# A change to a kernel

A Trainium2 kernel in raw Bass. Each change is traced through the code before it is run; then its result is given, and at the end why.

## The inputs

The reference program's inputs, by name, type and shape:

~~~text
x: float32 [16, 128, 1024]
ctx_4096: float32 [16, 128, 1024]
g_xattn: float32 [2]
g_ffn: float32 [2]
L0_ffn_base_W: float32 [1024, 1024]
L0_ffn_base_b: float32 [1024]
L0_ffn_router_W: float32 [15, 1024]
L0_ffn_router_b: float32 [15]
L0_ffn_A: float32 [8, 16, 1024]
L0_ffn_B: float32 [8, 1024, 16]
L0_ffn_expert_map: int32 [15]
L1_ffn_W: float32 [1024, 1024]
L1_ffn_b: float32 [1024]
L1_ffn_A: float32 [8, 1024, 16]
L1_ffn_B: float32 [8, 16, 1024]
L1_ffn_p_scores: float32 [8]
~~~

## The kernel

This version passes the check below. Parts that the changes do not touch are left out, as marked.

~~~python
import numpy as np
import concourse.bass as bass
from concourse import mybir
from contextlib import ExitStack
FP = mybir.dt.float32
FR = mybir.dt.float32r
ALU = mybir.AluOpType
ACT = mybir.ActivationFunctionType
AX = mybir.AxisListType
B, L, D = 16, 128, 1024
P = 128
KT = D // P
HALF = 512
E, R = 8, 16
ER = E * R
NR = 2 * E - 1
AR = ER + NR + 1
TOPK = int(2 * np.log(L))
assert TOPK == 9
LN_EPS, EPS, C_CLAMP, LORA_SCALE = 1e-5, 1e-6, 0.5, 2.0
NEG, NEG_TEST = -3.0e38, -1.0e38
(F_CYC, F_CYC_V, F_NEG, F_NEG_V, I_CORR_A, I_CORR_B, I_CYC_A, I_CYC_B, I_NEG_A, I_NEG_B, LAST_ROW,
# ... lines 23 to 46 left out
    def __init__(self, eng, sem, per):
        self.eng, self.sem, self.per = eng, sem, per
    def begin(self, b):
        self.base, self.n = b * self.per, 0
    def add(self, ins):
        self.n += 1
        ins.then_inc(self.sem, 1)
    def wait(self):
        self.eng.wait_ge(self.sem, self.base + self.n)
    def end(self):
        assert self.n == self.per, (self.n, self.per)
def exact3(nc, out, stat, mov, start, stop):
    nc.tensor.matmul(out, stat[1], mov[0], start=start, stop=False)
    nc.tensor.matmul(out, stat[0], mov[1], start=False, stop=False)
    return nc.tensor.matmul(out, stat[0], mov[0], start=False, stop=stop)
def correlation_and_routed_ffn(nc, x, ctx_in, g_x, g_f, w_t, bias, ar_t, rb, b_t, emap, consts, x2_dram):
    ctx = ExitStack()
    with ctx:
        def sb(name, shape, dt=FP):
            return ctx.enter_context(nc.sbuf_tensor(name, shape, dt))
        def pb(name, cols):
            return ctx.enter_context(nc.psum_tensor(name, [P, cols], FP))
        def sem(name):
            return ctx.enter_context(nc.semaphore(name))
# ... lines 71 to 143 left out
        SPLITS = [(w_t[k], D, wh[:, k, :], wl[:, k, :]) for k in range(KT)]
# ... lines 145 to 147 left out
        def staged(n):
            cols = SPLITS[n][1]
            v = stage[n % 2][:, 0:cols]
            return v if cols == D else v.rearrange("p (k a) -> p k a", a=AR)
        block = ctx.enter_context(nc.Block())
        def whole_loop(eng, first, body, last):
            first()
            with eng.Fori(0, (B - 2) // 2) as p:
                for s in (1, 2):
                    body(p * 2 + s, s % 2, p + (s // 2))
            body(B - 1, (B - 1) % 2, (B - 1) // 2)
            last()
        @block.sync
        def _(sp):
            sp.dma_start(cst[:, :, :], consts).then_inc(consts_in, 16)
            sp.dma_start(gates[:, 0:1], g_x[0:1].partition_broadcast(P)).then_inc(gates_in, 16)
            sp.dma_start(gates[:, 1:2], g_f[0:1].partition_broadcast(P)).then_inc(gates_in, 16)
            for s in range(2):
                sp.dma_start(cs[s][:, :], ctx_in[s]).then_inc(c_in[s], 16)
                sp.dma_start(xs[s][:, :], x[s]).then_inc(x_in[s], 16)
            sp.dma_start(gbias[:, :], bias.partition_broadcast(P)).then_inc(gbias_in, 16)
            sp.dma_start(rbb[:, :], rb.partition_broadcast(P)).then_inc(small_in, 16)
            sp.dma_start(mapi[:, :], emap.partition_broadcast(P)).then_inc(small_in, 16)
            for n in range(2):
                sp.dma_start(staged(n), SPLITS[n][0]).then_inc(stage_in[n], 16)
            def swaps(b):
                for src, dst, made, swap in ((kc, kcs, kc_sb, swap_c), (kn, kns, kn_sb, swap_n)):
                    sp.wait_ge(made, b + 1)
                    sp.dma_start(dst[0:P // 2, :], src[P // 2:P, :]).then_inc(swap, 16)
                    sp.dma_start(dst[P // 2:P, :], src[0:P // 2, :]).then_inc(swap, 16)
            def body(b, s, half):
                swaps(b)
                sp.wait_ge(x2_ready, b)
                sp.dma_start(x2_dram[b - 1], x2[:, :]).then_inc(x2_out, 16)
            def reload(b, s):
                sp.wait_ge(out_mm, b + 1)
                sp.dma_start(cs[s][:, :], ctx_in[b + 2]).then_inc(c_in[s], 16)
                sp.wait_ge(x1_ready, b + 1)
                sp.dma_start(xs[s][:, :], x[b + 2]).then_inc(x_in[s], 16)
            swaps(0)
            for n in range(2, len(SPLITS)):
                sp.wait_ge(stage_hi, n - 1)
                sp.wait_ge(stage_lo, n - 1)
                sp.dma_start(staged(n), SPLITS[n][0]).then_inc(stage_in[n % 2], 16)
            reload(0, 0)
            with sp.Fori(0, (B - 4) // 2) as p:
                for s in (1, 2):
                    body(p * 2 + s, s % 2, None)
                    reload(p * 2 + s, s % 2)
            body(B - 3, 1, None)
            reload(B - 3, 1)
            body(B - 2, 0, None)
            body(B - 1, 1, None)
            sp.wait_ge(x2_ready, B)
            sp.dma_start(x2_dram[B - 1], x2[:, :]).then_inc(x2_out, 16)
            sp.wait_ge(x2_out, 16 * B)
        @block.gpsimd
        def _(pool):
            chl, chf = Chain(pool, pool_l, 1), Chain(pool, pool_f, 1)
            nc.gpsimd.memset(pows[:, :], -0.5).then_inc(pow_ready, 1)
            def rstd(mv, rs, made, ready, ch, b):
                ch.begin(b)
                pool.wait_ge(made, b + 1)
                pool.nop(nofuse=True)
                ch.add(nc.gpsimd.tensor_scalar(rs[:, :], mv[:, 1:2], LN_EPS, None, ALU.add))
                ch.wait()
                nc.gpsimd.tensor_tensor(rs[:, :], rs[:, :], pows[:, :], ALU.pow).then_inc(ready, 1)
                ch.end()
            def l0(b):
                pool.wait_ge(mask_ready, b + 1)
                pool.wait_ge(e_done, b + 1)
                nc.gpsimd.tensor_tensor(wm[:, :], wm[:, :], ew[:, :], ALU.mult).then_inc(w_ready, 1)
            def x1_bias(b, s):
                pool.wait_ge(x1_ready, b + 1)
                pool.wait_ge(gb_ready, 1)
                if not (isinstance(b, int) and b == 0):
                    pool.wait_ge(x2_ready, b)
                nc.gpsimd.tensor_tensor(x1b[:, :], x1[s][:, :], gbias[:, :], ALU.add).then_inc(x1b_ready, 1)
            pool.wait_ge(pow_ready, 1)
            rstd(mv0, rs0, mv0_ready, rs0_ready, chl, 0)
            l0(0)
            rstd(mv0, rs0, mv0_ready, rs0_ready, chl, 1)
            with pool.Fori(0, (B - 2) // 2) as p:
                for s in (1, 2):
                    b = p * 2 + s
                    rstd(mv1, rs1, mv1_ready, rs1_ready, chf, b - 1)
                    x1_bias(b - 1, (s - 1) % 2)
                    l0(b)
                    rstd(mv0, rs0, mv0_ready, rs0_ready, chl, b + 1)
            for b in (B - 1, B):
                rstd(mv1, rs1, mv1_ready, rs1_ready, chf, b - 1)
                x1_bias(b - 1, (b - 1) % 2)
                if b < B:
                    l0(b)
        @block.scalar
        def _(act):
            def setup():
                act.wait_ge(gates_in, 32)
                nc.scalar.activation(tg[:, :], gates[:, :], ACT.Tanh).then_inc(tanh_done, 1)
            def split_weights():
                for n, (_, _, hi, _) in enumerate(SPLITS):
                    act.wait_ge(stage_in[n % 2], 16 * (n // 2 + 1))
                    nc.scalar.activation(hi, staged(n), ACT.Copy).then_inc(stage_hi, 1)
# ... lines 251 to 271 left out
            def wt_out(b):
                act.wait_ge(wt_mm, b + 1)
                nc.scalar.activation(wts[:, :], ps_x[:, :], ACT.Copy).then_inc(wt_sb, 1)
            def yt_out(b):
                act.wait_ge(yt_mm, b + 1)
                if not (isinstance(b, int) and b == 0):
                    act.wait_ge(main_mm, b)
                nc.scalar.activation(yh[:, :, :], ps_x[:, :].rearrange("p (k t) -> p k t", t=P),
                                     ACT.Copy).then_inc(yt_hi, 1)
            def router_exp(b):
                act.wait_ge(lm_ready, b + 1)
                nc.scalar.activation(pe_[:, :], lg[:, :], ACT.Exp, bias=nlm[:, 0:1],
                                     accum_out=psum_[:, 0:1]).then_inc(pexp, 1)
            def ht_out(b):
                act.wait_ge(ht_mm, b + 1)
                if not (isinstance(b, int) and b == 0):
                    act.wait_ge(lora_mm, b)
                nc.scalar.activation(hth[:, :], ps_t[:, 0:P], ACT.Copy).then_inc(ht_hi, 1)
            def first():
                setup()
                k_out(0)
                corr_exp(0)
                wt_out(0)
                split_weights()
            def body(b, s, half):
                k_out(b)
                yt_out(b - 1)
                corr_exp(b)
                wt_out(b)
                router_exp(b - 1)
                ht_out(b - 1)
            def last():
                yt_out(B - 1)
                router_exp(B - 1)
                ht_out(B - 1)
# ... lines 307 to 312 left out
                def step(ins):
                    n[0] += 1
                    ins.then_inc(setup_dve, 1)
# ... lines 316 to 325 left out
            def split_weights():
                for n, (_, _, hi, lo) in enumerate(SPLITS):
                    dve.wait_ge(stage_hi, n + 1)
                    nc.vector.tensor_tensor(lo, staged(n), hi.bitcast(FP), ALU.subtract).then_inc(stage_lo, 1)
            def stats(src, mv, ready, ch):
                for h in range(2):
                    ch.add(nc.vector.bn_stats(bn[:, h, :], src[:, h * HALF:(h + 1) * HALF]))
                ch.wait()
                dve.nop(nofuse=True)
                nc.vector.bn_aggr(mv[:, :], bn[:, :, :]).then_inc(ready, 1)
# ... lines 336 to 353 left out
            def yt_low(b):
                dve.wait_ge(yt_hi, b + 1)
                nc.vector.tensor_tensor(yl[:, :, :], ps_x[:, :].rearrange("p (k t) -> p k t", t=P),
                                        yh[:, :, :].bitcast(FP), ALU.subtract).then_inc(yt_lo, 1)
            def products(b):
                dve.wait_ge(q_mm, b + 1)
                dve.wait_ge(kc_sb, b + 1)
                if not (isinstance(b, int) and b == 0):
                    dve.wait_ge(out_mm, b)
                chl.add(nc.vector.tensor_tensor(pa[:, :], ps_y[:, :], kc[:, :], ALU.mult))
                dve.wait_ge(swap_c, 32 * (b + 1))
                nc.vector.tensor_tensor(pbm[:, :], ps_y[:, :], kcs[:, :], ALU.mult).then_inc(prod_ab, 1)
# ... lines 366 to 450 left out
            def ht_low(b):
                dve.wait_ge(ht_hi, b + 1)
                nc.vector.tensor_tensor(htl[:, :], ps_t[:, 0:P], hth[:, :].bitcast(FP),
                                        ALU.subtract).then_inc(ht_lo, 1)
# ... lines 455 to 462 left out
            def first():
                setup()
                ln_x(0, 0, 0)
                products(0)
                top_lags(0)
                split_weights()
                conv(0, 0)
                ln_x(1, 1, 0)
# ... lines 471 to 483 left out
            def last():
                ln_x1(B - 1, (B - 1) % 2)
                yt_low(B - 1)
                router(B - 1)
                ht_low(B - 1)
                x2_out_step(B - 1)
# ... lines 490 to 498 left out
            def cols(h):
                return slice(h * HALF, (h + 1) * HALF)
            def transform(out, mat, data, done):
                for h in range(2):
                    ins = nc.tensor.matmul(out[:, cols(h)], cst[:, mat, :], data[:, cols(h)], start=True, stop=True)
                ins.then_inc(done, 1)
# ... lines 505 to 515 left out
            def correlate(b):
                pe.wait_ge(prod_ab, b + 1)
                for g in range(KT):
                    blk = slice(g * P, (g + 1) * P)
                    nc.tensor.matmul(ps_y[:, blk], pa[:, blk], cst[:, I_CORR_A, :], start=True, stop=False)
                    ins = nc.tensor.matmul(ps_y[:, blk], pbm[:, blk], cst[:, I_CORR_B, :], start=False, stop=True)
                ins.then_inc(corr_mm, 1)
            def weights_back(b):
                pe.wait_ge(w_ready, b + 1)
                for g in range(KT):
                    blk = slice(g * P, (g + 1) * P)
                    ins = nc.tensor.transpose(ps_x[:, blk], wm[:, blk], cst[:, IDENT, :])
                ins.then_inc(wt_mm, 1)
# ... lines 529 to 541 left out
            def transpose_y(b):
                pe.wait_ge(y_ready, b + 1)
                for g in range(KT):
                    blk = slice(g * P, (g + 1) * P)
                    ins = nc.tensor.transpose(ps_x[:, blk], y[:, blk], cst[:, IDENT, :])
                ins.then_inc(yt_mm, 1)
# ... lines 548 to 559 left out
            def transpose_h(b):
                pe.wait_ge(hw_ready, b + 1)
                nc.tensor.transpose(ps_t[:, 0:P], hw[:, :], cst[:, IDENT, :]).then_inc(ht_mm, 1)
            def lora(b):
                pe.wait_ge(ht_lo, b + 1)
                for h in range(2):
                    ins = exact3(nc, ps_f[:, cols(h)], (hth[:, :], htl[:, :]), (bh[:, cols(h)], bl[:, cols(h)]),
                                 False, True)
                ins.then_inc(lora_mm, 1)
            def first():
                pe.wait_ge(consts_in, 16)
                forward(0, 0, 0)
                pe.wait_ge(kn_sb, 1)
                correlate(0)
                weights_back(0)
                convolve(0, 0)
            def body(b, s, half):
                forward(b, s, half)
                pe.wait_ge(kn_sb, b + 1)
                transpose_y(b - 1)
                correlate(b)
                ffn_main(b - 1)
                weights_back(b)
                transpose_h(b - 1)
                lora(b - 1)
                convolve(b, s)
            def last():
                pe.wait_ge(wn_prod, B)
                transpose_y(B - 1)
                ffn_main(B - 1)
                transpose_h(B - 1)
                lora(B - 1)
            whole_loop(pe, first, body, last)
def attention_and_clamped_ffn(nc, ctx_in, ctx_t, g_x, g_f, w_t, bias, a_t, b_t, pscores, consts, x2_dram, out):
    ctx = ExitStack()
    with ctx:
        def sb(name, shape, dt=FP):
            return ctx.enter_context(nc.sbuf_tensor(name, shape, dt))
        def pb(name, cols):
            return ctx.enter_context(nc.psum_tensor(name, [P, cols], FP))
        def sem(name):
            return ctx.enter_context(nc.semaphore(name))
        TILES = D // P
        GT = 2
        GROUPS = TILES // GT
        GC = GT * P
        ident = sb("ident2", [P, P])
        wh, wl = sb("w1_hi", [P, KT, D], FR), sb("w1_lo", [P, KT, D], FR)
        ah, al = sb("a1_hi", [P, KT, ER], FR), sb("a1_lo", [P, KT, ER], FR)
        bh, bl = sb("b1_hi", [P, D], FR), sb("b1_lo", [P, D], FR)
        zbias = sb("z_bias", [P, D])
        pbc = sb("p_scores_b", [P, E])
        gates, tg = sb("gates2", [P, 2]), sb("tanh_gates2", [P, 2])
        pow_n, pow_p = sb("minus_half", [P, 1]), sb("plus_half", [P, 2])
        x2 = [sb(f"x2in_{s}", [P, D]) for s in range(2)]
        c = sb("ctx_stage", [P, D])
        q = sb("ln_out", [P, D])
        ch = [sb(f"c_hi_{s}", [P, D], FR) for s in range(2)]
        cl = [sb(f"c_lo_{s}", [P, D], FR) for s in range(2)]
        qh = [sb(f"q_hi_{s}", [P, D], FR) for s in range(2)]
        ql = [sb(f"q_lo_{s}", [P, D], FR) for s in range(2)]
        vh, vl = sb("v_t_hi", [P, KT, P], FR), sb("v_t_lo", [P, KT, P], FR)
        pr = [sb(f"probs_{s}", [P, D]) for s in range(2)]
        pth = [sb(f"probs_t_hi_{s}", [P, KT, GC], FR) for s in range(2)]
        ptl = [sb(f"probs_t_lo_{s}", [P, KT, GC], FR) for s in range(2)]
        nmx = sb("neg_row_max", [P, TILES])
        rsum = sb("row_sum", [P, TILES])
        rinv = sb("row_inv", [P, TILES])
        x3 = [sb(f"x3_{s}", [P, D]) for s in range(2)]
        z = sb("z", [P, D])
        yh, yl = sb("y_t_hi", [P, KT, P], FR), sb("y_t_lo", [P, KT, P], FR)
        bn = sb("bn2", [P, 2, 6])
        mv2, mv3 = sb("mean_var_x2", [P, 2]), sb("mean_var_x3", [P, 2])
        rs2, rs3 = sb("rstd_x2", [P, 1]), sb("rstd_x3", [P, 1])
        us = sb("u_scaled", [P, ER])
        uth, utl = sb("u_t_hi", [P, P], FR), sb("u_t_lo", [P, P], FR)
        nrm = sb("square_sums", [P, 4])
        nrt = sb("norm_roots", [P, 2])
        gam = sb("gamma", [P, 1])
        x4 = sb("x4", [P, D])
        ps_s = [pb(f"ps_s{s}", D) for s in range(2)]
        ps_t = [pb(f"ps_t{s}", HALF) for s in range(2)]
        ps_o = pb("ps_o", HALF)
        ps_f = pb("ps_f2", HALF)
        const_in, gates_in, small_in = sem("const2_in"), sem("gates2_in"), sem("small2_in")
        x2_in = [sem("x2_in0"), sem("x2_in1")]
        c_in, ct_in = sem("c2_in"), sem("ct2_in")
        stage_in = [sem("stage2_in0"), sem("stage2_in1")]
        stage_hi, stage_lo = sem("stage2_hi"), sem("stage2_lo")
        tanh_done, pow_ready, out_done = sem("tanh2_done"), sem("pow2_ready"), sem("out_done")
        mv2_r, mv3_r, rs2_r, rs3_r = sem("mv2_r"), sem("mv3_r"), sem("rs2_r"), sem("rs3_r")
        q_r, q_hi, q_lo = sem("q2_r"), sem("q2_hi"), sem("q2_lo")
        c_hi, c_lo, v_hi, v_lo = sem("c2_hi"), sem("c2_lo"), sem("v2_hi"), sem("v2_lo")
        s_mm, t_mm, av_mm = sem("s_mm"), sem("t_mm"), sem("av_mm")
        yt_mm, z_mm, u_mm, ut_mm, m_mm = sem("yt2_mm"), sem("z_mm"), sem("u_mm"), sem("ut_mm"), sem("m_mm")
        max_r, exp_r, inv_r, prob_r = sem("max_r"), sem("exp_r"), sem("inv_r"), sem("prob_r")
        t_hi, t_lo, x3_r = sem("t_hi"), sem("t_lo"), sem("x3_r")
        y_r, yt_hi, yt_lo = sem("y2_r"), sem("yt2_hi"), sem("yt2_lo")
        u_r, ut_hi, ut_lo = sem("u_r"), sem("ut_hi"), sem("ut_lo")
        m_sb, sq_m, z_r, sq_z, root_r, zm_r, x4_r = (sem("m_sb"), sem("sq_m"), sem("z_r"), sem("sq_z"),
                                                     sem("root_r"), sem("z_plus_m"), sem("x4_r"))
        dve_q, dve_y, dve_g = sem("dve_q"), sem("dve_y"), sem("dve_g")
        pool_q, pool_y, pool_n = sem("pool_q"), sem("pool_y"), sem("pool_n")
        stage = [x4, z]
        SPLITS = [(w_t[k], wh[:, k, :], wl[:, k, :]) for k in range(KT)]
        SPLITS += [(b_t, bh[:, :], bl[:, :]), (a_t, ah[:, :, :].rearrange("p k a -> p (k a)"),
                                               al[:, :, :].rearrange("p k a -> p (k a)"))]
        block = ctx.enter_context(nc.Block())
        def fixed(b, below):
            return isinstance(b, int) and b < below
        def cols(h):
            return slice(h * HALF, (h + 1) * HALF)
        def all_batches(eng, batch):
            batch(0, 0, 0, False, False, True)
            batch(1, 1, 1, True, False, True)
            with eng.Fori(0, (B - 4) // 2) as p:
                for s in (0, 1):
                    batch(p * 2 + (s + 2), s, p + (s + 1), True, True, True)
            batch(B - 2, 0, (B - 1) // 2, True, True, True)
            batch(B - 1, 1, B // 2, True, True, False)
        @block.sync
        def _(sp):
            sp.dma_start(x2[0][:, :], x2_dram[0]).then_inc(x2_in[0], 16)
            sp.dma_start(c[:, :], ctx_in[0]).then_inc(c_in, 16)
            sp.dma_start(gates[:, 0:1], g_x[1:2].partition_broadcast(P)).then_inc(gates_in, 16)
            sp.dma_start(gates[:, 1:2], g_f[1:2].partition_broadcast(P)).then_inc(gates_in, 16)
            sp.dma_start(ident[:, :], consts[:, IDENT, :]).then_inc(const_in, 16)
            sp.dma_start(x2[1][:, :], x2_dram[1]).then_inc(x2_in[1], 16)
            for n in range(2):
                sp.dma_start(stage[n][:, :], SPLITS[n][0]).then_inc(stage_in[n], 16)
            sp.dma_start(zbias[:, :], bias.partition_broadcast(P)).then_inc(small_in, 16)
            sp.dma_start(pbc[:, :], pscores.partition_broadcast(P)).then_inc(small_in, 16)
            def load_ctx_t(b):
                sp.wait_ge(c_lo, b + 1)
                sp.dma_start(c[:, :].rearrange("p (k c) -> p k c", c=P), ctx_t[b]).then_inc(ct_in, 16)
            def load_ctx(b):
                sp.wait_ge(v_lo, b)
                sp.dma_start(c[:, :], ctx_in[b]).then_inc(c_in, 16)
            def load_x2(b, s):
                sp.wait_ge(x3_r, GROUPS * (b - 1))
                sp.dma_start(x2[s][:, :], x2_dram[b]).then_inc(x2_in[s], 16)
            def store(b):
                sp.wait_ge(x4_r, b + 1)
                sp.dma_start(out[b], x4[:, :]).then_inc(out_done, 16)
            load_ctx_t(0)
            for n in range(2, len(SPLITS)):
                if n == 6:
                    load_ctx(1)
                    load_ctx_t(1)
                sp.wait_ge(stage_hi, n - 1)
                sp.wait_ge(stage_lo, n - 1)
                sp.dma_start(stage[n % 2][:, :], SPLITS[n][0]).then_inc(stage_in[n % 2], 16)
            def batch(b, s, half_next, ffn, fin, more):
                if fin:
                    store(b - 2)
                if ffn and more:
                    load_x2(b + 1, 1 - s)
                    load_ctx(b + 1)
                    load_ctx_t(b + 1)
            all_batches(sp, batch)
            store(B - 2)
            store(B - 1)
            sp.wait_ge(out_done, 16 * B)
        @block.gpsimd
        def _(pool):
            chq, chy, chn = Chain(pool, pool_q, 2), Chain(pool, pool_y, 1), Chain(pool, pool_n, 1)
            nc.gpsimd.memset(pow_n[:, :], -0.5).then_inc(pow_ready, 1)
            nc.gpsimd.memset(pow_p[:, :], 0.5).then_inc(pow_ready, 1)
            pool.wait_ge(pow_ready, 2)
            def rstd_x2(b):
                chq.begin(b)
                pool.wait_ge(mv2_r, b + 1)
                pool.nop(nofuse=True)
                chq.add(nc.gpsimd.tensor_scalar(rs2[:, :], mv2[:, 1:2], LN_EPS, None, ALU.add))
                chq.wait()
                chq.add(nc.gpsimd.tensor_tensor(rs2[:, :], rs2[:, :], pow_n[:, :], ALU.pow))
                chq.wait()
                pool.nop(nofuse=True)
                nc.gpsimd.tensor_scalar(rs2[:, :], rs2[:, :], float(L) ** -0.5, None, ALU.mult).then_inc(rs2_r, 1)
                chq.end()
            def low_parts(b, s):
                pool.wait_ge(q_hi, b + 1)
                nc.gpsimd.tensor_tensor(ql[s][:, :], q[:, :], qh[s][:, :].bitcast(FP), ALU.subtract).then_inc(q_lo, 1)
                pool.wait_ge(c_hi, b + 1)
                nc.gpsimd.tensor_tensor(cl[s][:, :], c[:, :], ch[s][:, :].bitcast(FP),
                                        ALU.subtract).then_inc(c_lo, 1)
            def v_low(b):
                pool.wait_ge(v_hi, b + 1)
                nc.gpsimd.tensor_tensor(vl[:, :, :], c[:, :].rearrange("p (k c) -> p k c", c=P),
                                        vh[:, :, :].bitcast(FP), ALU.subtract).then_inc(v_lo, 1)
            def normalise(b, n):
                pool.wait_ge(inv_r, TILES * b + n + 1)
                pool.nop(nofuse=True)
                nc.gpsimd.tensor_scalar(pr[n % 2][:, :], pr[n % 2][:, :], rinv[:, n:n + 1], tg[:, 0:1],
                                        ALU.mult, ALU.mult).then_inc(prob_r, 1)
            def rstd_x3(b):
                chy.begin(b)
                pool.wait_ge(mv3_r, b + 1)
                pool.nop(nofuse=True)
                chy.add(nc.gpsimd.tensor_scalar(rs3[:, :], mv3[:, 1:2], LN_EPS, None, ALU.add))
                chy.wait()
                nc.gpsimd.tensor_tensor(rs3[:, :], rs3[:, :], pow_n[:, :], ALU.pow).then_inc(rs3_r, 1)
                chy.end()
            def roots(b):
                chn.begin(b)
                pool.wait_ge(sq_z, 2 * (b + 1))
                pool.wait_ge(sq_m, 2 * (b + 1))
                chn.add(nc.gpsimd.tensor_tensor(nrt[:, :], nrm[:, 0:2], nrm[:, 2:4], ALU.add))
                chn.wait()
                nc.gpsimd.tensor_tensor(nrt[:, :], nrt[:, :], pow_p[:, :], ALU.pow).then_inc(root_r, 1)
                chn.end()
            def batch(b, s, half_next, ffn, fin, more):
                for n in range(TILES - 1):
                    if n == 0 and fin:
                        roots(b - 2)
                    if n == 2:
                        v_low(b)
                        if ffn:
                            rstd_x3(b - 1)
                    if n == 4 and more:
                        rstd_x2(b + 1)
                    normalise(b, n + 1)
                    if n == 4 and more:
                        low_parts(b + 1, 1 - s)
                if more:
                    normalise(b + 1, 0)
            rstd_x2(0)
            low_parts(0, 0)
            pool.wait_ge(tanh_done, 1)
            normalise(0, 0)
            all_batches(pool, batch)
            roots(B - 2)
            rstd_x3(B - 1)
            roots(B - 1)
        @block.scalar
        def _(act):
            def high_parts(b, s):
                act.wait_ge(q_r, b + 1)
                if not fixed(b, 2):
                    act.wait_ge(s_mm, TILES * (b - 1))
                nc.scalar.activation(qh[s][:, :], q[:, :], ACT.Copy).then_inc(q_hi, 1)
                act.wait_ge(c_in, 16 * (b + 1))
                nc.scalar.activation(ch[s][:, :], c[:, :], ACT.Copy).then_inc(c_hi, 1)
            def v_high(b):
                act.wait_ge(ct_in, 16 * (b + 1))
                if not fixed(b, 1):
                    act.wait_ge(av_mm, GROUPS * b)
                nc.scalar.activation(vh[:, :, :], c[:, :].rearrange("p (k c) -> p k c", c=P),
                                     ACT.Copy).then_inc(v_hi, 1)
            def exps(b, n):
                act.wait_ge(max_r, TILES * b + n + 1)
                if not (fixed(b, 1) and n < 2):
                    act.wait_ge(t_mm, 2 * TILES * b + 2 * (n - 1))
                nc.scalar.activation(pr[n % 2][:, :], ps_s[n % 2][:, :], ACT.Exp, bias=nmx[:, n:n + 1],
                                     accum_out=rsum[:, n:n + 1]).then_inc(exp_r, 1)
            def tile_high(b, n):
                g = n // GT
                for h in range(2):
                    act.wait_ge(t_mm, 2 * (TILES * b + n) + h + 1)
                    if n % GT == 0 and not (fixed(b, 1) and g < 2):
                        act.wait_ge(av_mm, GROUPS * b + g - 1)
                    nc.scalar.activation(pth[g % 2][:, 4 * h:4 * h + 4, (n % GT) * P:(n % GT + 1) * P],
                                         ps_t[h][:, :].rearrange("p (k t) -> p k t", t=P),
                                         ACT.Copy).then_inc(t_hi, 1)
            def y_high(b):
                for h in range(2):
                    act.wait_ge(yt_mm, 2 * b + h + 1)
                    if not fixed(b, 1):
                        act.wait_ge(z_mm, 2 * b)
                    nc.scalar.activation(yh[:, 4 * h:4 * h + 4, :],
                                         ps_t[h][:, :].rearrange("p (k t) -> p k t", t=P),
                                         ACT.Copy).then_inc(yt_hi, 1)
            def u_high(b):
                act.wait_ge(ut_mm, b + 1)
                if not fixed(b, 1):
                    act.wait_ge(m_mm, 2 * b)
                nc.scalar.activation(uth[:, :], ps_f[:, 0:P], ACT.Copy).then_inc(ut_hi, 1)
            def m_out(b, h):
                act.wait_ge(m_mm, 2 * b + h + 1)
                if not fixed(b, 1) and h == 0:
                    act.wait_ge(out_done, 16 * b)
                    act.wait_ge(root_r, b)
                nc.scalar.activation(x4[:, cols(h)], ps_f[:, :], ACT.Copy).then_inc(m_sb, 1)
                act.wait_ge(m_sb, 2 * b + h + 1)
                nc.scalar.activation(ps_f[:, :], ps_f[:, :], ACT.Square,
                                     accum_out=nrm[:, 2 * h + 1:2 * h + 2]).then_inc(sq_m, 1)
            def z_squares(b, h):
                act.wait_ge(z_r, 2 * b + h + 1)
                nc.scalar.activation(ps_f[:, :], z[:, cols(h)], ACT.Square,
                                     accum_out=nrm[:, 2 * h:2 * h + 1]).then_inc(sq_z, 1)
            def split(n):
                act.wait_ge(stage_in[n % 2], 16 * (n // 2 + 1))
                nc.scalar.activation(SPLITS[n][1], stage[n % 2][:, :], ACT.Copy).then_inc(stage_hi, 1)
            def batch(b, s, half_next, ffn, fin, more):
                for n in range(TILES):
                    if n == 7 and ffn:
                        z_squares(b - 1, 0)
                    tile_high(b, n)
                    if n < TILES - 2:
                        exps(b, n + 2)
                    elif more:
                        exps(b + 1, n + 2 - TILES)
                    if n == 0 and fin:
                        z_squares(b - 2, 1)
                    if n == 1:
                        v_high(b)
                    if n == 3 and ffn:
                        y_high(b - 1)
                    if n == 4 and more:
                        high_parts(b + 1, 1 - s)
                    if n == 4 and ffn:
                        u_high(b - 1)
                    if n == 5 and ffn:
                        m_out(b - 1, 0)
                        m_out(b - 1, 1)
                    if not ffn:
                        for m in range(n, n + 1 if n < TILES - 1 else len(SPLITS)):
                            split(m)
            act.wait_ge(gates_in, 32)
            nc.scalar.activation(tg[:, :], gates[:, :], ACT.Tanh).then_inc(tanh_done, 1)
            high_parts(0, 0)
            exps(0, 0)
            exps(0, 1)
            all_batches(act, batch)
            z_squares(B - 2, 1)
            y_high(B - 1)
            u_high(B - 1)
            m_out(B - 1, 0)
            m_out(B - 1, 1)
            z_squares(B - 1, 0)
            z_squares(B - 1, 1)
        @block.vector
        def _(dve):
            chq, chy, chg = Chain(dve, dve_q, 2), Chain(dve, dve_y, 2), Chain(dve, dve_g, 4)
            def stats(src, mv, ready, ch):
                for h in range(2):
                    ch.add(nc.vector.bn_stats(bn[:, h, :], src[:, cols(h)]))
                ch.wait()
                dve.nop(nofuse=True)
                nc.vector.bn_aggr(mv[:, :], bn[:, :, :]).then_inc(ready, 1)
            def x2_stats(b, s, half):
                chq.begin(b)
                dve.wait_ge(x2_in[s], 16 * (half + 1))
                stats(x2[s], mv2, mv2_r, chq)
                chq.end()
            def ln_x2(b, s):
                dve.wait_ge(rs2_r, b + 1)
                if not fixed(b, 2):
                    dve.wait_ge(yt_mm, 2 * (b - 1))
                nc.vector.tensor_scalar(q[:, :], x2[s][:, :], mv2[:, 0:1], rs2[:, 0:1],
                                        ALU.subtract, ALU.mult).then_inc(q_r, 1)
            def x3_stats(b, s):
                chy.begin(b)
                dve.wait_ge(x3_r, GROUPS * (b + 1))
                stats(x3[s], mv3, mv3_r, chy)
                chy.end()
            def ln_x3(b, s, last):
                dve.wait_ge(rs3_r, b + 1)
                dve.wait_ge(q_lo, b + 1 if last else b + 2)
                nc.vector.tensor_scalar(q[:, :], x3[s][:, :], mv3[:, 0:1], rs3[:, 0:1],
                                        ALU.subtract, ALU.mult).then_inc(y_r, 1)
            def row_max(b, n):
                dve.wait_ge(s_mm, TILES * b + n + 1)
                if not fixed(b, 1):
                    dve.wait_ge(exp_r, TILES * (b - 1) + n + 1)
                nc.vector.tensor_reduce(nmx[:, n:n + 1], ps_s[n % 2][:, :], AX.X, ALU.max,
                                        negate=True).then_inc(max_r, 1)
            def inverse_sum(b, n):
                dve.wait_ge(exp_r, TILES * b + n + 1)
                if not fixed(b, 1):
                    dve.wait_ge(prob_r, TILES * (b - 1) + n + 1)
                nc.vector.reciprocal(rinv[:, n:n + 1], rsum[:, n:n + 1]).then_inc(inv_r, 1)
            def tile_low(b, n):
                g = n // GT
                for h in range(2):
                    dve.wait_ge(t_hi, 2 * (TILES * b + n) + h + 1)
                    part = (slice(None), slice(4 * h, 4 * h + 4), slice((n % GT) * P, (n % GT + 1) * P))
                    nc.vector.tensor_tensor(ptl[g % 2][part], ps_t[h][:, :].rearrange("p (k t) -> p k t", t=P),
                                            pth[g % 2][part].bitcast(FP), ALU.subtract).then_inc(t_lo, 1)
            def residual(b, s, g):
                dve.wait_ge(av_mm, GROUPS * b + g + 1)
                if g == 0 and not fixed(b, 2):
                    dve.wait_ge(x4_r, b - 1)
                part = slice(g * GC, (g + 1) * GC)
                nc.vector.tensor_tensor(x3[s][:, part], ps_o[:, 0:GC], x2[s][:, part], ALU.add).then_inc(x3_r, 1)
            def y_low(b):
                for h in range(2):
                    dve.wait_ge(yt_hi, 2 * b + h + 1)
                    nc.vector.tensor_tensor(yl[:, 4 * h:4 * h + 4, :],
                                            ps_t[h][:, :].rearrange("p (k t) -> p k t", t=P),
                                            yh[:, 4 * h:4 * h + 4, :].bitcast(FP), ALU.subtract).then_inc(yt_lo, 1)
            def add_bias(b, h):
                dve.wait_ge(z_mm, 2 * b + h + 1)
                if not fixed(b, 1) and h == 0:
                    dve.wait_ge(x4_r, b)
                nc.vector.tensor_tensor(z[:, cols(h)], ps_f[:, :], zbias[:, cols(h)], ALU.add).then_inc(z_r, 1)
            def scale_u(b):
                dve.wait_ge(u_mm, b + 1)
                nc.vector.tensor_tensor(us[:, :].rearrange("p (e r) -> p e r", r=R),
                                        ps_f[:, 0:ER].rearrange("p (e r) -> p e r", r=R),
                                        pbc[:, :].unsqueeze(2).to_broadcast([P, E, R]), ALU.mult).then_inc(u_r, 1)
            def u_low(b):
                dve.wait_ge(ut_hi, b + 1)
                nc.vector.tensor_tensor(utl[:, :], ps_f[:, 0:P], uth[:, :].bitcast(FP),
                                        ALU.subtract).then_inc(ut_lo, 1)
            def finish(b, s):
                chg.begin(b)
                dve.wait_ge(root_r, b + 1)
                chg.add(nc.vector.tensor_scalar(gam[:, :], nrt[:, 1:2], EPS, None, ALU.add))
                chg.wait()
                chg.add(nc.vector.reciprocal(gam[:, :], gam[:, :]))
                chg.wait()
                chg.add(nc.vector.tensor_scalar(gam[:, :], gam[:, :], nrt[:, 0:1], C_CLAMP, ALU.mult, ALU.mult))
                chg.wait()
                chg.add(nc.vector.tensor_scalar(gam[:, :], gam[:, :], 1.0, None, ALU.min))
                chg.wait()
                chg.end()
                nc.vector.scalar_tensor_tensor(x4[:, :], x4[:, :], gam[:, 0:1], z[:, :],
                                               ALU.mult, ALU.add).then_inc(zm_r, 1)
                dve.wait_ge(zm_r, b + 1)
                nc.vector.scalar_tensor_tensor(x4[:, :], x4[:, :], tg[:, 1:2], x3[s][:, :],
                                               ALU.mult, ALU.add).then_inc(x4_r, 1)
            def split(n):
                dve.wait_ge(stage_hi, n + 1)
                nc.vector.tensor_tensor(SPLITS[n][2], stage[n % 2][:, :], SPLITS[n][1].bitcast(FP),
                                        ALU.subtract).then_inc(stage_lo, 1)
            def batch(b, s, half_next, ffn, fin, more):
                for n in range(TILES):
                    if n == 7 and ffn:
                        add_bias(b - 1, 0)
                    if n < TILES - 1:
                        inverse_sum(b, n + 1)
                    elif more:
                        inverse_sum(b + 1, 0)
                    tile_low(b, n)
                    if n < TILES - 2:
                        row_max(b, n + 2)
                    elif more:
                        row_max(b + 1, n + 2 - TILES)
                    if n == 0 and fin:
                        add_bias(b - 2, 1)
                    if n == 1 and fin:
                        finish(b - 2, s)
                    if n == 1 and ffn:
                        residual(b - 1, 1 - s, 3)
                        x3_stats(b - 1, 1 - s)
                    if n == 2 and ffn:
                        ln_x3(b - 1, 1 - s, False)
                    if n in (3, 5, 7):
                        residual(b, s, (n - 3) // 2)
                    if n == 3 and ffn:
                        y_low(b - 1)
                    if n == 3 and more:
                        x2_stats(b + 1, 1 - s, half_next)
                    if n == 4 and more:
                        ln_x2(b + 1, 1 - s)
                    if n == 4 and ffn:
                        scale_u(b - 1)
                        u_low(b - 1)
                    if not ffn:
                        for m in range(n, n + 1 if n < TILES - 1 else len(SPLITS)):
                            split(m)
            x2_stats(0, 0, 0)
            ln_x2(0, 0)
            row_max(0, 0)
            row_max(0, 1)
            inverse_sum(0, 0)
            dve.wait_ge(tanh_done, 1)
            dve.wait_ge(small_in, 32)
            all_batches(dve, batch)
            add_bias(B - 2, 1)
            finish(B - 2, 0)
            residual(B - 1, 1, 3)
            x3_stats(B - 1, 1)
            ln_x3(B - 1, 1, True)
            y_low(B - 1)
            scale_u(B - 1)
            u_low(B - 1)
            add_bias(B - 1, 0)
            add_bias(B - 1, 1)
            finish(B - 1, 1)
        @block.tensor
        def _(pe):
            def scores(b, s, n):
                if n == 0:
                    pe.wait_ge(q_lo, b + 1)
                    pe.wait_ge(c_lo, b + 1)
                if not (fixed(b, 1) and n < 2):
                    pe.wait_ge(exp_r, TILES * b + n - 1)
                blk = slice(n * P, (n + 1) * P)
                for h in range(2):
                    ins = exact3(nc, ps_s[n % 2][:, cols(h)], (ch[s][:, blk], cl[s][:, blk]),
                                 (qh[s][:, cols(h)], ql[s][:, cols(h)]), True, True)
                ins.then_inc(s_mm, 1)
            def transposes(b, n, behind_y):
                pe.wait_ge(prob_r, TILES * b + n + 1)
                for h in range(2):
                    if behind_y:
                        pe.wait_ge(yt_lo, 2 * (b - 1) + h + 1)
                    elif not (fixed(b, 1) and n == 0):
                        pe.wait_ge(t_lo, 2 * (TILES * b + n) + h - 1)
                    for k in range(4):
                        src = pr[n % 2][:, (4 * h + k) * P:(4 * h + k + 1) * P]
                        ins = nc.tensor.transpose(ps_t[h][:, k * P:(k + 1) * P], src, ident[:, :])
                    ins.then_inc(t_mm, 1)
            def values(b, g, part):
                if part == 0:
                    pe.wait_ge(v_lo, b + 1)
                    pe.wait_ge(t_lo, 2 * (TILES * b + GT * (g + 1)))
                    if not (fixed(b, 1) and g == 0):
                        pe.wait_ge(x3_r, GROUPS * b + g)
                for k in range(4 * part, 4 * part + 4):
                    ins = exact3(nc, ps_o[:, 0:GC], (vh[:, k, :], vl[:, k, :]),
                                 (pth[g % 2][:, k, :], ptl[g % 2][:, k, :]), k == 0, k == KT - 1)
                if part == 1:
                    ins.then_inc(av_mm, 1)
            def transposes_y(b, tiles_before):
                pe.wait_ge(y_r, b + 1)
                for h in range(2):
                    pe.wait_ge(t_lo, 2 * tiles_before + h - 1)
                    for k in range(4):
                        ins = nc.tensor.transpose(ps_t[h][:, k * P:(k + 1) * P],
                                                  q[:, (4 * h + k) * P:(4 * h + k + 1) * P], ident[:, :])
                    ins.then_inc(yt_mm, 1)
            def u_product(b):
                pe.wait_ge(yt_lo, 2 * (b + 1))
                pe.wait_ge(stage_lo, len(SPLITS))
                if not fixed(b, 1):
                    pe.wait_ge(sq_z, 2 * b)
                for k in range(KT):
                    ins = exact3(nc, ps_f[:, 0:ER], (yh[:, k, :], yl[:, k, :]), (ah[:, k, :], al[:, k, :]),
                                 k == 0, k == KT - 1)
                ins.then_inc(u_mm, 1)
            def transpose_u(b):
                pe.wait_ge(u_r, b + 1)
                nc.tensor.transpose(ps_f[:, 0:P], us[:, :], ident[:, :]).then_inc(ut_mm, 1)
            def m_product(b, h):
                if h == 0:
                    pe.wait_ge(ut_lo, b + 1)
                else:
                    pe.wait_ge(sq_m, 2 * b + 1)
                exact3(nc, ps_f[:, :], (uth[:, :], utl[:, :]), (bh[:, cols(h)], bl[:, cols(h)]),
                       True, True).then_inc(m_mm, 1)
            def z_product(b, h, ks):
                if ks[0] == 0:
                    if h == 0:
                        pe.wait_ge(sq_m, 2 * b + 2)
                    else:
                        pe.wait_ge(sq_z, 2 * b + 1)
                for k in ks:
                    ins = exact3(nc, ps_f[:, :], (yh[:, k, :], yl[:, k, :]),
                                 (wh[:, k, cols(h)], wl[:, k, cols(h)]), k == 0, k == KT - 1)
                if ks[-1] == KT - 1:
                    ins.then_inc(z_mm, 1)
            def batch(b, s, half_next, ffn, fin, more):
                for n in range(TILES):
                    if n < TILES - 2:
                        scores(b, s, n + 2)
                    elif more:
                        scores(b + 1, 1 - s, n + 2 - TILES)
                    transposes(b, n, ffn and n == 4)
                    if ffn and n == 3:
                        transposes_y(b - 1, TILES * b + 4)
                    if ffn and n == 4:
                        u_product(b - 1)
                    if ffn and n == 5:
                        m_product(b - 1, 0)
                    if ffn and n == 6:
                        z_product(b - 1, 0, range(0, 5))
                    if ffn and n == 7:
                        z_product(b - 1, 1, range(0, 5))
                    if n < 2:
                        if ffn:
                            values(b - 1, GROUPS - 1, n)
                    else:
                        values(b, (n - 2) // 2, n % 2)
                    if ffn and n == 4:
                        transpose_u(b - 1)
                    if ffn and n == 5:
                        m_product(b - 1, 1)
                    if ffn and n == 6:
                        z_product(b - 1, 0, range(5, 8))
                    if ffn and n == 7:
                        z_product(b - 1, 1, range(5, 8))
            pe.wait_ge(const_in, 16)
            scores(0, 0, 0)
            scores(0, 0, 1)
            all_batches(pe, batch)
            values(B - 1, GROUPS - 1, 0)
            values(B - 1, GROUPS - 1, 1)
            transposes_y(B - 1, TILES * B)
            u_product(B - 1)
            transpose_u(B - 1)
            m_product(B - 1, 0)
            m_product(B - 1, 1)
            z_product(B - 1, 0, range(KT))
            z_product(B - 1, 1, range(KT))
def build(nc, t):
    x2_dram = nc.dram_tensor("x2_dram", [B, L, D], FP, kind="Internal").ap()
    correlation_and_routed_ffn(nc, t["x"], t["ctx"], t["g_xattn"], t["g_ffn"],
                               t["w0"].rearrange("(k p) o -> k p o", p=P), t["b0"],
                               t["ar0"].rearrange("(k p) a -> p k a", p=P), t["rb0"], t["B0"], t["emap"],
                               t["consts"], x2_dram)
    attention_and_clamped_ffn(nc, t["ctx"], t["ctx_t"].rearrange("b (k p) c -> b p k c", p=P), t["g_xattn"],
                              t["g_ffn"], t["w1"].rearrange("(k p) o -> k p o", p=P), t["b1"], t["A1"],
                              t["B1"], t["p_scores"], t["consts"], x2_dram, t["out"])
def kernel(x, ctx_4096, g_xattn, g_ffn, L0_ffn_base_W, L0_ffn_base_b, L0_ffn_router_W, L0_ffn_router_b, L0_ffn_A,
           L0_ffn_B, L0_ffn_expert_map, L1_ffn_W, L1_ffn_b, L1_ffn_A, L1_ffn_B, L1_ffn_p_scores):
    import concourse.bacc as _bacc
    from concourse.bass_utils import run_bass_kernel_spmd as _run
    a0 = np.asarray(L0_ffn_A).reshape(ER, D).T
    pad = np.zeros((D, 1), np.float32)
    a1 = np.asarray(L1_ffn_A).transpose(1, 0, 2).reshape(KT, P, ER)
    lay = {
        "x": x, "ctx": ctx_4096, "ctx_t": np.asarray(ctx_4096).transpose(0, 2, 1),
        "g_xattn": g_xattn, "g_ffn": g_ffn,
# ... lines 1176 to 1184 left out
    for name, a in lay.items():
        a = np.ascontiguousarray(a)
        arrays[f"in_{name}"] = a
        t[name] = nc.dram_tensor(f"in_{name}", a.shape, mybir.dt.from_np(a.dtype), kind="ExternalInput").ap()
    t["out"] = nc.dram_tensor("out_0", (B, L, D), FP, kind="ExternalOutput").ap()
# ... lines 1190 to 1193 left out
~~~

## The check

Each version is built for the chip and then run in the instruction-level simulator with its race detector on. The run must end, and the outputs must be finite and agree with the reference within bounds. A version can fail by a data race, a semaphore race, a deadlock, NaN or inf, wrong values, a read of memory that it has not written, or a refusal by the build. The simulator fills memory that was never written with NaN and refuses most reads of bytes that still belong to an earlier tile.

## Change 1, to the kernel above

~~~diff
--- before.py
+++ after.py
@@ -703,18 +703,20 @@
                 sp.dma_start(out[b], x4[:, :]).then_inc(out_done, 16)
             load_ctx_t(0)
             for n in range(2, len(SPLITS)):
+                if n == 3:
+                    load_ctx(1)
                 if n == 6:
-                    load_ctx(1)
                     load_ctx_t(1)
                 sp.wait_ge(stage_hi, n - 1)
                 sp.wait_ge(stage_lo, n - 1)
                 sp.dma_start(stage[n % 2][:, :], SPLITS[n][0]).then_inc(stage_in[n % 2], 16)
             def batch(b, s, half_next, ffn, fin, more):
+                if ffn and more:
+                    load_x2(b + 1, 1 - s)
+                    load_ctx(b + 1)
                 if fin:
                     store(b - 2)
                 if ffn and more:
-                    load_x2(b + 1, 1 - s)
-                    load_ctx(b + 1)
                     load_ctx_t(b + 1)
             all_batches(sp, batch)
             store(B - 2)
@@ -737,9 +739,10 @@
                 pool.nop(nofuse=True)
                 nc.gpsimd.tensor_scalar(rs2[:, :], rs2[:, :], float(L) ** -0.5, None, ALU.mult).then_inc(rs2_r, 1)
                 chq.end()
-            def low_parts(b, s):
+            def q_low(b, s):
                 pool.wait_ge(q_hi, b + 1)
                 nc.gpsimd.tensor_tensor(ql[s][:, :], q[:, :], qh[s][:, :].bitcast(FP), ALU.subtract).then_inc(q_lo, 1)
+            def c_low(b, s):
                 pool.wait_ge(c_hi, b + 1)
                 nc.gpsimd.tensor_tensor(cl[s][:, :], c[:, :], ch[s][:, :].bitcast(FP),
                                         ALU.subtract).then_inc(c_lo, 1)
@@ -770,21 +773,23 @@
                 chn.end()
             def batch(b, s, half_next, ffn, fin, more):
                 for n in range(TILES - 1):
+                    normalise(b, n + 1)
                     if n == 0 and fin:
                         roots(b - 2)
-                    if n == 2:
+                    if n == 1:
                         v_low(b)
-                        if ffn:
-                            rstd_x3(b - 1)
+                    if n == 2 and ffn:
+                        rstd_x3(b - 1)
+                    if n == 3 and more:
+                        c_low(b + 1, 1 - s)
+                        rstd_x2(b + 1)
                     if n == 4 and more:
-                        rstd_x2(b + 1)
-                    normalise(b, n + 1)
-                    if n == 4 and more:
-                        low_parts(b + 1, 1 - s)
+                        q_low(b + 1, 1 - s)
                 if more:
                     normalise(b + 1, 0)
             rstd_x2(0)
-            low_parts(0, 0)
+            q_low(0, 0)
+            c_low(0, 0)
             pool.wait_ge(tanh_done, 1)
             normalise(0, 0)
             all_batches(pool, batch)
@@ -793,12 +798,15 @@
             roots(B - 1)
         @block.scalar
         def _(act):
-            def high_parts(b, s):
+            def q_high(b, s):
                 act.wait_ge(q_r, b + 1)
                 if not fixed(b, 2):
                     act.wait_ge(s_mm, TILES * (b - 1))
                 nc.scalar.activation(qh[s][:, :], q[:, :], ACT.Copy).then_inc(q_hi, 1)
+            def c_high(b, s):
                 act.wait_ge(c_in, 16 * (b + 1))
+                if not fixed(b, 2):
+                    act.wait_ge(s_mm, TILES * (b - 1))
                 nc.scalar.activation(ch[s][:, :], c[:, :], ACT.Copy).then_inc(c_hi, 1)
             def v_high(b):
                 act.wait_ge(ct_in, 16 * (b + 1))
@@ -855,6 +863,8 @@
                     if n == 7 and ffn:
                         z_squares(b - 1, 0)
                     tile_high(b, n)
+                    if n == 5 and ffn:
+                        m_out(b - 1, 0)
                     if n < TILES - 2:
                         exps(b, n + 2)
                     elif more:
@@ -865,19 +875,21 @@
                         v_high(b)
                     if n == 3 and ffn:
                         y_high(b - 1)
-                    if n == 4 and more:
-                        high_parts(b + 1, 1 - s)
+                    if n == 3 and more:
+                        c_high(b + 1, 1 - s)
                     if n == 4 and ffn:
                         u_high(b - 1)
+                    if n == 4 and more:
+                        q_high(b + 1, 1 - s)
                     if n == 5 and ffn:
-                        m_out(b - 1, 0)
                         m_out(b - 1, 1)
                     if not ffn:
                         for m in range(n, n + 1 if n < TILES - 1 else len(SPLITS)):
                             split(m)
             act.wait_ge(gates_in, 32)
             nc.scalar.activation(tg[:, :], gates[:, :], ACT.Tanh).then_inc(tanh_done, 1)
-            high_parts(0, 0)
+            q_high(0, 0)
+            c_high(0, 0)
             exps(0, 0)
             exps(0, 1)
             all_batches(act, batch)
@@ -987,34 +999,37 @@
                 for n in range(TILES):
                     if n == 7 and ffn:
                         add_bias(b - 1, 0)
+                    if n in (4, 6):
+                        residual(b, s, n // 2 - 2)
+                    if n == 0 and ffn:
+                        residual(b - 1, 1 - s, 2)
+                    if n == 0 and fin:
+                        add_bias(b - 2, 1)
                     if n < TILES - 1:
                         inverse_sum(b, n + 1)
                     elif more:
                         inverse_sum(b + 1, 0)
-                    tile_low(b, n)
                     if n < TILES - 2:
                         row_max(b, n + 2)
                     elif more:
                         row_max(b + 1, n + 2 - TILES)
-                    if n == 0 and fin:
-                        add_bias(b - 2, 1)
-                    if n == 1 and fin:
-                        finish(b - 2, s)
+                    tile_low(b, n)
                     if n == 1 and ffn:
                         residual(b - 1, 1 - s, 3)
                         x3_stats(b - 1, 1 - s)
                     if n == 2 and ffn:
                         ln_x3(b - 1, 1 - s, False)
-                    if n in (3, 5, 7):
-                        residual(b, s, (n - 3) // 2)
+                    if n == 2 and fin:
+                        finish(b - 2, s)
                     if n == 3 and ffn:
                         y_low(b - 1)
                     if n == 3 and more:
                         x2_stats(b + 1, 1 - s, half_next)
+                    if n == 4 and ffn:
+                        scale_u(b - 1)
                     if n == 4 and more:
                         ln_x2(b + 1, 1 - s)
                     if n == 4 and ffn:
-                        scale_u(b - 1)
                         u_low(b - 1)
                     if not ffn:
                         for m in range(n, n + 1 if n < TILES - 1 else len(SPLITS)):
@@ -1027,6 +1042,7 @@
             dve.wait_ge(tanh_done, 1)
             dve.wait_ge(small_in, 32)
             all_batches(dve, batch)
+            residual(B - 1, 1, 2)
             add_bias(B - 2, 1)
             finish(B - 2, 0)
             residual(B - 1, 1, 3)
~~~

### Trace

1. The diff, in order, all in the second kernel.
 - Sync, setup loop: `load_ctx(1)` moves from n == 6 to n == 3 (buffer `c`, semaphores `v_lo`, `c_in`).
 - Sync, `batch`: `load_x2` and `load_ctx` now precede `store(b - 2)`; `load_ctx_t` stays after it.
 - Pool: `low_parts` becomes `q_low` and `c_low`. `normalise(b, n + 1)` leads each trip, `v_low` is at n=1, `rstd_x3` at n=2, `c_low` then `rstd_x2` at n=3, `q_low` at n=4.
 - Scalar: `high_parts` is split, `c_high` gains an `s_mm` wait and sits at n=3; `q_high` follows `u_high`; `m_out(b-1, 0)` precedes `exps` at n=5.
 - Vector: residuals 0, 1 move to the head of n=4, 6; residual 2 to n=0 of the next batch; `row_max` precedes `tile_low`; `finish` goes to n=2; `scale_u` precedes `ln_x2`.
 - Vector epilogue: `residual(B - 1, 1, 2)` is added.

2. Sync setup loop: can the earlier `load_ctx(1)` stall weight staging for ever? Before n=3, stages 0 to 2 are issued. `sp.wait_ge(v_lo, b)` needs v_lo=1, from `v_low(0)` at Pool n=1 after `normalise(0, 2)`. That needs inv_r=3 (Vector n=1), which needs exp_r=3 (`exps(0, 2)`, Scalar n=0). `v_high(0)` is at Scalar n=1 and needs ct_in=16 from `load_ctx_t(0)`. Splits up to 2 need only stages already issued. Scalar n=3 then runs `c_high(1)` (c_in=32, just loaded) before `split(3)`. At n=6, `load_ctx_t(1)` needs c_lo=2: `c_low(1)` follows `normalise(0, 4)`, needing inv_r=5 from Vector n=3 and exp_r=5 from Scalar n=2. No cycle.

3. Buffer `c`: may a load land while someone reads it? `load_ctx(b+1)` waits v_lo=b+1; `v_low(b)` waited `v_hi`, so both readers of the transposed context have finished. `load_ctx_t(b+1)` waits c_lo=b+2; `c_low` waited `c_hi`, so both readers of the plain context have finished. The two loads of each semaphore are separated by those waits, so no increments mix. `load_x2(b+1, 1-s)` waits x3_r=4b, which is all four residuals of b-1, including the two that moved into batch b.

4. The new home of `ch` and `cl`: `c_high(b+1)` writes `ch[1-s]`, last read by the scores of b-1. Formerly `q_high` ran first and carried the wait; now `act.wait_ge(s_mm, TILES * (b - 1))` stands inside `c_high` too, giving 8b for argument b+1, which is all scores through batch b-1. For b=1 it is s_mm=8. `fixed(b, 2)` drops it for 0 and 1, the first uses. `cl` is written after `c_hi`, `ql` after `q_hi`; each inherits the order.

5. `q`: `ln_x3(b-1)` at Vector n=2 waits q_lo=b+1, so `q_low(b)`, which ran after `q_hi`, is over. `ln_x2(b+1)` at n=4 waits yt_mm=2b, so `transposes_y(b-1)` has read `q`. For `ln_x2(1)` there is no such wait; it waits rs2_r=2, and `rstd_x2(1)` comes on Pool after `q_low(0)` and its cores run their shares in order, while `q_low(0)` waited `q_hi`. The read is covered.

6. Residuals against `ps_o`: `values(b, 1, 0)` at Tensor n=4 needs x3_r=4b+1; `residual(b, s, 0)` heads Vector n=4 and needs av_mm=4b+1 from Tensor n=3. `values(b, 2, 0)` at n=6 needs 4b+2; residual 1 heads Vector n=6 and needs av_mm from Tensor n=5. `values(b-1, 3, 0)` at Tensor n=0 needs 4(b-1)+3; residual 2 is first at Vector n=0 and needs the end of the previous batch's Tensor n=7 values. Residual 3 at n=1 needs Tensor n=1. The last batch gives residuals 0 and 1 in the loop, 2 and 3 after it: av_mm 63 then 64. Counts reach 64.

7. `x3[s]`: residual 0 waits x4_r=b-1, set by `finish(b-2)`, now at n=2 and so still ahead of n=4. `finish(b-2)` needs root_r=b-1 from Pool n=0; `roots` follows `normalise(b, 1)`, which needs inv_r=8b+2 at Vector n=0, then sq_z from Scalar n=0. `add_bias(b-2, 1)` is ahead of `inverse_sum` at n=0. No dependency runs backward.

8. Could n=2 and n=3 block? `ln_x3` needs `rstd_x3(b-1)` on Pool n=2, after `normalise(b, 3)`; its inverse_sum(b,3) leads Vector n=2. At n=3, `row_max(b, 5)` needs `scores(b, 5)`, first on Tensor n=3, with exp_r=8b+4 from Scalar n=1. `tile_low(b, 3)` follows, releasing `transposes_y` (t_lo from 16b+7), then `y_high`, `y_low`, `x2_stats`. Pool's `c_low` waits for `c_high`, behind `y_high`; c_in comes from a sync load that needs only Vector n=1 and Pool n=1, no longer `store`. `rstd_x2` then needs `x2_stats`. It closes.

9. n=4: Vector does residual 0, inverse_sum(b,5), row_max(b,6), tile_low(b,4), `scale_u`, `ln_x2`, `u_low`. Tensor does scores, transposes, `u_product`, values, `transpose_u`. `scale_u` needs only `u_product`; `transpose_u` needs u_r, and `u_high` runs before `q_high` on Scalar, so neither waits on `ln_x2`. `ln_x2` needs Pool n=3. `q_high` needs q_r, then `q_low` frees Pool. `normalise(b, 5)` precedes `q_low`, so Tensor n=5 is not starved.

10. n=5: `m_out(b-1, 0)` needs m_mm=2b-1, from `m_product` after `transposes(b, 5)` and ut_lo. It also needs out_done=16(b-1): `store(b-2)` follows `load_ctx(b+1)`, which is free by Pool n=1, and x4_r from Vector n=2. It does not need `exps(b, 7)`, now behind it. `m_product(b-1, 1)` waits sq_m=2b-1, so the `ps_f` bank stays exclusive.

11. n=6, 7 and the wrap: `scores(b+1, 0)` at Tensor n=6 needs q_lo and c_lo at b+2, done at Pool n=4 and n=3. `row_max(b+1, 0)` depends on it and on nothing from its own `tile_low`. `add_bias(b-1, 0)` at n=7 needs `z_product` from Tensor n=6 and feeds `z_squares`, heading Scalar n=7. `normalise(b+1, 0)` needs inverse_sum at Vector n=7. Staging buffers `x4` and `z` stay guarded by `u_product`'s wait stage_lo=10.

12. No new operand or space appears; every moved instruction keeps its engine and operands. The riskiest new access is the early `c_high` write of `ch`, closed by `act.wait_ge(s_mm, TILES * (b - 1))`; the riskiest order is residual 2 in the next batch, closed by its leading place at n=0 and its epilogue call. The forecast is that the version runs to the end and agrees.

Verdict before the run: it passes the check (chance of passing: 90 in 100).

### Result

The version passed the check.

## Why change 1 passed

A near version deadlocked:

~~~text
DeadlockException: Deadlock detected!
simulate(): machine quiescent with 55 timeline(s) still parked — deadlock:
  core 0 I-1738: parked on SemWait { wait: SyncWait { sync_type: semaphore, id: 173, ant_name: Some("stage2_hi"), wait_mode: sem_ge_imm, wait_value: Some(4), wait_reg: None }, receive_overhead_ns: 0 }
  core 0 I-1868: parked on SemWait { wait: SyncWait { sync_type: semaphore, id: 185, ant_name: Some("c2_hi"), wait_mode: sem_ge_imm, wait_value: Some(2), wait_reg: None }, receive_overhead_ns: 35 }
[cut]
~~~

From that version to this one:

~~~diff
--- before.py
+++ after.py
@@ -704,6 +704,7 @@
             load_ctx_t(0)
             for n in range(2, len(SPLITS)):
+                if n == 3:
+                    load_ctx(1)
                 if n == 6:
-                    load_ctx(1)
                     load_ctx_t(1)
                 sp.wait_ge(stage_hi, n - 1)
@@ -711,9 +712,10 @@
                 sp.dma_start(stage[n % 2][:, :], SPLITS[n][0]).then_inc(stage_in[n % 2], 16)
             def batch(b, s, half_next, ffn, fin, more):
+                if ffn and more:
+                    load_x2(b + 1, 1 - s)
+                    load_ctx(b + 1)
                 if fin:
                     store(b - 2)
                 if ffn and more:
-                    load_x2(b + 1, 1 - s)
-                    load_ctx(b + 1)
                     load_ctx_t(b + 1)
             all_batches(sp, batch)
~~~

The setup is where this edit could most easily break. Scalar now runs `c_high(1)` in trip n == 3 of batch 0, ahead of `split(3)`, and it waits for c_in = 32, which only `load_ctx(1)` supplies. In this version Sync issues that load at n == 3, when its passed stage waits ask for only one split (`stage_hi` 1, from n == 2). Its own wait, v_lo = 1, comes from `v_low(0)` in Pool trip 1, which needs no split after `split(0)`. So `c_high(1)` is fed and `split(3)` follows.

The near version kept `load_ctx(1)` at n == 6. Sync first had to pass n == 5, where `sp.wait_ge(stage_hi, n - 1)` asks for 4, that is `split(3)`. That split sat behind `c_high(1)`, which waited for the load. The message as cut does not print Scalar's own wait for c_in, but it shows two waits that this stall leaves: a wait for stage2_hi at 4 (likely Sync at n == 5 or Vector in `split(3)`) and one for c2_hi at 2, which is Pool in `c_low(1)`.

The rule comes from the code: each engine takes its waits in program order, so the load must not sit behind a split queued after its consumer. In the original kernel `high_parts(1)` stood in trip 4, after `split(3)`, so n == 6 was early enough.

On a chip. No chip run of this version is shown, and a pass in the simulator leaves that open.

The trace in hindsight. Step 2 decided it: it followed `load_ctx(1)` to v_lo = 1 and saw `c_high(1)` fed before `split(3)`. It did not test the old place at n == 6, which the near run shows to be fatal.

Step 3 is wrong in "including the two that moved into batch b": only residual 2 moved there; residual 3 already stood in trip 1 of the next batch. The wait x3_r = 4b still covers both.

The pass settles in the simulator the order doubts of steps 6 to 11. The trace rested on no left-out line.

To carry over. When a consumer moves ahead of other work on its in-order engine, check that the load feeding it is not queued behind a wait for that same work, above all in the setup loop.
